# A change to a kernel

A Trainium2 kernel in raw Bass. Each change is traced through the code before it is run; then its result is given, and at the end why.

## The kernel

This version passes the check below. Parts that the changes do not touch are left out, as marked.

~~~python
from collections import deque, namedtuple
from contextlib import ExitStack
import concourse.bass as bass
from concourse import mybir
ALU = mybir.AluOpType
ACT = mybir.ActivationFunctionType
AX = mybir.AxisListType
F32 = mybir.dt.float32
F32R = mybir.dt.float32r
I32 = mybir.dt.int32
P = 128
BANK = 512
RING = 4
TURN_BANKS = 3
QG = 256
PAIRS = 8
GROUPS = 8
CHUNKS = 4
PT_SLOTS = 12
PV_BATCH = 6
SCORE_LEAD = 1.4
PROJ_LEAD = 2
WEIGHTS_FIRST = 5
LN_EPS = 1e-5
MASKED = -2.38e38
LOWEST = -3.4e38
PRIMED = 1
MOD_MIN = 0.25
HOP = 60.0
DRAIN = 180.0
DOUBLING = 3600.0
NEVER = 1e18
Step = namedtuple("Step", "kind key bank use")
def tiles_of(g):
    return 2 * g + 2
def chunks(g):
    return (tiles_of(g) + 3) // 4
def piece(g, r, c):
    tiles = 2 * g + r // 2 + 1
    starts = list(range(0, tiles, BANK // P)) + [tiles]
    if tiles > 1 and tiles % (BANK // P) == 1:
        starts[-2] -= 1
    return starts[c] * P, (starts[c + 1] - starts[c]) * P
def group_before(p, g, n=1):
    i = p * GROUPS + g - n
    return (i // GROUPS, i % GROUPS) if i >= 0 else None
class Plan:
    IN_RING = ("score", "bcast", "out", "proj", "back")
    EMPTIES = {"top": "score", "lo": "proj", "value": "proj", "spread": "bcast", "add": "out", "resid": "back"}
# ... lines 50 to 55 left out
        ends = [(PAIRS - 1, c) for c in range(CHUNKS)]
# ... lines 57 to 87 left out
    KINDS = dict(pe=("score", "turn", "pv", "bcast", "out", "proj", "back"),
                 act=("spread", "hi", "value", "take", "exp"),
                 dve=("norm", "sum", "lo", "add", "resid", "top", "take"))
    FIRST = dict(act=("spread", "hi", "value"), dve=("sum", "norm", "lo"))
    BIAS = dict(act=dict(take=-800.0), dve=dict(take=300.0, add=2000.0))
    def at(self, kind, *key):
        return self.done.get((kind, key), NEVER)
    def ring_free(self):
        u = len(self.uses)
        return self.emptied.get(u - RING, NEVER) if u >= RING else 0.0
# ... lines 98 to 124 left out
                behind = at("turn", past[0], past[1], min((k0 + w) // P, tiles_of(past[1])) - 1)
# ... lines 126 to 141 left out
    def bank_of(self, kind, *key):
        u = self.uses[kind, key]
        return u % RING, u // RING
# ... lines 145 to 167 left out
        bank = use = 0
# ... lines 169 to 180 left out
    def choose(self, engine, now, soon):
        for kind in self.FIRST[engine]:
            if soon.get(kind, NEVER) <= now:
                return kind
        bias = self.BIAS[engine]
        able = [(t + bias.get(kind, 0.0), kind) for kind, t in soon.items() if t <= now]
        return min(able)[1] if able else None
    def choose_pe(self, now, soon):
        def able(kind):
            return soon.get(kind, NEVER) <= now
        def place(kind, steps_in):
            if not self.ahead[kind]:
                return NEVER
            key = self.ahead[kind][0]
            return key[0] * GROUPS + key[1] + steps_in(key)
        score_at = place("score", lambda k: (k[2] * chunks(k[1]) + k[3]) / (4.0 * chunks(k[1])))
        turn_at = place("turn", lambda k: k[2] / float(tiles_of(k[1])))
# ... lines 198 to 217 left out
def adaln_block(nc, x, w_qkv, w_out, Wr, br, W1, b1, W2, b2, c_in, wmod, out):
    _, S, E = x.shape
    _, H, D3 = w_qkv.shape
    D = D3 // 3
    NE, FF, _ = W1.shape
    T = S // P
    NC = S // BANK
    TPC = BANK // P
    FT = FF // P
    Q_SCALE = float(D) ** -0.5
    BODY = 12
    ROUNDS = -(-(T + NE - 1) // BODY)
    SLOTS = ROUNDS * BODY
    CHOSEN = 4
    LOADED = 5
    LOADS = 6
    ROW = E + 1
    IN_SLOTS = 12
    EXPERT = 2 * FF + FT + E
# ... lines 237 to 239 left out
    with ExitStack() as ctx:
        def sb(name, shape, dt=F32):
            return ctx.enter_context(nc.sbuf_tensor(name, shape, dt))
        def sem(name):
            return ctx.enter_context(nc.semaphore(name))
        x_sb = sb("x_sb", [P, T, E])
# ... lines 246 to 255 left out
        accT = sb("accT", [P, S])
# ... lines 257 to 260 left out
        ident = sb("ident", [P, P])
        causal = sb("causal", [P, BANK])
        w1_rows = sb("w1_rows", [P, NE * FT, E])
        after = probs[:].rearrange("p a r s -> p (a r s)")
# ... lines 265 to 267 left out
        chosen = after[:, NE * EXPERT:(NE + CHOSEN) * EXPERT].rearrange(
            "p (s c) -> p s c", s=CHOSEN)
        rows = after[:, (NE + CHOSEN) * EXPERT:(NE + CHOSEN) * EXPERT + T * ROW].rearrange(
            "p (t c) -> p t c", t=T)
        token_nos = sb("token_nos", [P, T], I32)
# ... lines 273 to 288 left out
        stats = sb("stats", [P, T, 6])
        mean_var = sb("mean_var", [P, T, 2])
# ... lines 291 to 294 left out
        rstd = sb("rstd", [P, T])
        sorting = pT[:].rearrange("p s c -> p (s c)")
        sort_end = [0]
        def sort_table(n, width):
            first = sort_end[0]
            sort_end[0] = first + n * width
            return sorting[:, first:first + n * width].rearrange("p (r c) -> p r c", c=width)
# ... lines 302 to 308 left out
        PAD_T, PAD_E = T // 2, NE // 2
# ... lines 310 to 316 left out
        tile_nos = sb("tile_nos", [P, SLOTS + CHOSEN])
        ended = sort_table(SLOTS + CHOSEN, NE)
        expert_f = sb("expert_f", [P, SLOTS + CHOSEN])
        tile_expert = sb("tile_expert", [P, SLOTS + CHOSEN], I32)
        earlier = sb("earlier", [P, P])
        ones = sb("ones", [P, P])
        zeros = sb("zeros", [P, E])
        spare_nos = sb("spare_nos", [P, SLOTS + LOADED, 1], I32)
        x_sorted = nc.dram_tensor("x_sorted", [(SLOTS + LOADED) * P, ROW], F32).ap()
        y_rows = nc.dram_tensor("y_rows", [S + (SLOTS + LOADED) * P, E], F32).ap()
        ps = ctx.enter_context(nc.psum_tensor("ps", [P, 8, BANK], F32))
        ps_ring = ps[:, 0:RING, :]
        ps_turn = ps[:, RING:RING + TURN_BANKS, :]
        ps_o = ps[:, 7, :]
        ps_five = ps[:, 0:5, :]
        ps_two = ps[:, 5:7, :]
# ... lines 333 to 352 left out
        bank_free = [sem(f"bank_free{b}") for b in range(RING)]
# ... lines 354 to 369 left out
        numbered = sem("numbered")
        scattered = sem("scattered")
        zero_made = sem("zero_made")
        zero_stored = sem("zero_stored")
        tile_read = [sem(f"tile_read{k}") for k in range(LOADS)]
        tile_turned = sem("tile_turned")
        loads_begun = sem("loads_begun")
        tile_h_ready = sem("tile_h_ready")
        expert_copied = sem("expert_copied")
        hid_full = sem("hid_full")
        hid_ready = sem("hid_ready")
        y_full = sem("y_full")
        y_taken = sem("y_taken")
        stores_begun = sem("stores_begun")
        y_stored = [sem(f"y_stored{k}") for k in range(4)]
        y_in = [sem(f"y_in{c}") for c in range(NC)]
        out_ready = sem("out_ready")
        out_stored = sem("out_stored")
        x_tiles = x.rearrange("a (t p) e -> p (a t) e", p=P)
        out_tiles = out.rearrange("a (t p) e -> p (a t) e", p=P)
        w_qkv_pairs = w_qkv.rearrange("e (n h) d -> n e h d", h=2)
        w_out_pairs = w_out.rearrange("(n h) d e -> n (h d) e", h=2)
        tile_in = hT[:, 0:IN_SLOTS * ROW].rearrange("p (s c) -> p s c", s=IN_SLOTS)
        tile_hT = v_sb[:, 0:2, :]
        tile_y = v_sb[:, 4:8, :]
        hidT = oT[:].rearrange("p (s f n) -> p s f n", s=4, f=FT)
        y_back = accT[:].rearrange("p (t d) -> p t d", t=T)
        x_sorted_rows = x_sorted.rearrange("(i p) d -> p i d", p=P)
        x_sorted_tiles = x_sorted.rearrange("(i p) d -> i p d", p=P)
        y_tiles = y_rows[0:S, :].rearrange("(t p) d -> p t d", p=P)
        def stored(k):
            return 16 * (k // 4 + 1) + 16
        def own_half(h):
            return slice(D * h, D * h + D)
        block = ctx.enter_context(nc.Block())
        @block.sync
        def _(sp):
            def load_pair(pair):
                for j in range(3):
                    sp.dma_start(w_pair[:, pair % 2, j, :].rearrange("e (h d) -> e h d", h=2),
                                 w_qkv_pairs[pair, :, :, j * D:(j + 1) * D]).then_inc(w_in[pair % 2], 16)
            def load_out(pair):
                sp.dma_start(wo_pair[:, pair % 2, :], w_out_pairs[pair]).then_inc(wo_in[pair % 2], 16)
            for c in range(NC):
                sp.dma_start(x_sb[:, TPC * c:TPC * c + TPC, :],
                             x_tiles[:, TPC * c:TPC * c + TPC, :]).then_inc(x_in[c], 16)
                if c == 0:
                    sp.dma_start(c_col[:], c_in.rearrange("a e -> e a")).then_inc(mod_in, 16)
# ... lines 418 to 422 left out
            sp.dma_start(wr_rows[:], Wr).then_inc(late_in, 16)
            sp.wait_ge(zero_made, 2)
            sp.dma_start(x_sorted_rows[:, :, 0:E],
                         zeros[:].unsqueeze(1).broadcast_to([P, SLOTS + LOADED, E])).then_inc(zero_stored, 16)
            sp.dma_start(x_sorted_rows[:, :, E:ROW].bitcast(I32), spare_nos[:],
                         allow_slow_non_contiguous=True).then_inc(zero_stored, 16)
            sp.dma_start(br_b[:], br.rearrange("(a n) -> a n", a=1).broadcast_to([P, NE])).then_inc(late_in, 16)
            def double_keys(pair, c):
                k_bank, k_use = plan.bank_of("proj", pair, c, 1)
                sp.wait_ge(bank_free[k_bank], k_use + 1)
                cols = slice(c * BANK, (c + 1) * BANK)
                for h in range(2):
                    sp.dma_start(k_split[h][own_half(1 - h), :, cols].bitcast(F32),
                                 k_split[h][own_half(h), :, cols].bitcast(F32)).then_inc(k_doubled[c], 16)
# ... lines 437 to 453 left out
            sp.dma_start(experts[:, :, 2 * FF + FT:EXPERT],
                         b2.rearrange("(a e) d -> a e d", a=1).broadcast_to([P, NE, E])).then_inc(w2_in, 16)
            sp.wait_ge(scattered, 16 * T)
            for k in range(LOADED):
                sp.dma_start(tile_in[:, k, :], x_sorted_tiles[k]).then_inc(tile_read[k], 16)
            with sp.Fori(0, ROUNDS) as rnd:
                for k in range(BODY):
                    sp.wait_ge(tile_turned, rnd * BODY + k + 1)
                    sp.sem_inc(loads_begun, 1)
                    old = k + LOADED - IN_SLOTS
                    old = old if old >= -4 else old + 4
                    sp.wait_ge(y_stored[old % 4], rnd * (16 * BODY // 4) + stored(old))
                    sp.dma_start(tile_in[:, (k + LOADED) % IN_SLOTS, :], x_sorted_tiles[rnd * BODY + k + LOADED]
                                 ).then_inc(tile_read[(k + LOADED) % LOADS], 16)
            for k in range(4):
                sp.wait_ge(y_stored[k], 16 * (SLOTS // 4) + 16)
            for c in range(NC):
                sp.dma_start(y_back[:, TPC * c:TPC * c + TPC, :],
                             y_tiles[:, TPC * c:TPC * c + TPC, :]).then_inc(y_in[c], 16)
            for c in range(NC):
                sp.wait_ge(out_ready, c + 1)
                sp.dma_start(out_tiles[:, TPC * c:TPC * c + TPC, :],
                             y_back[:, TPC * c:TPC * c + TPC, :]).then_inc(out_stored, 16)
            for k in range(LOADS):
                sp.wait_ge(tile_read[k], 16 * (SLOTS // LOADS + (1 if k < LOADED else 0)))
            sp.wait_ge(out_stored, 16 * NC)
        @block.gpsimd
        def _(pool):
            nc.gpsimd.memset(ident[:], 0.0).then_inc(ident_made, 1)
            nc.gpsimd.memset(causal[:], 0.0).then_inc(ident_made, 1)
            nc.gpsimd.iota(expert_no[:], pattern=[[1, NE]], base=-NE, channel_multiplier=0,
                           allow_small_or_imprecise_dtypes=True).then_inc(ident_made, 1)
            nc.gpsimd.iota(steps_of_p[:], pattern=[[P, T]], base=0, channel_multiplier=0,
                           allow_small_or_imprecise_dtypes=True).then_inc(ident_made, 1)
            nc.gpsimd.iota(tile_nos[:], pattern=[[1, SLOTS + CHOSEN]], base=0, channel_multiplier=0,
                           allow_small_or_imprecise_dtypes=True).then_inc(ident_made, 1)
            nc.gpsimd.memset(ones[:], 1.0).then_inc(ident_made, 1)
            pool.wait_ge(ident_made, 6)
            nc.gpsimd.affine_select(out=ident[:], in_=ident[:], compare_op=ALU.not_equal, fill=1.0,
                                    base=0, pattern=[[-1, P]], channel_multiplier=1).then_inc(ident_made, 1)
            nc.gpsimd.affine_select(out=causal[:, BANK - P:], in_=causal[:, BANK - P:], compare_op=ALU.is_ge, fill=MASKED,
                                    base=0, pattern=[[-1, P]], channel_multiplier=1).then_inc(ident_made, 1)
            nc.gpsimd.affine_select(out=earlier[:], in_=ones[:], compare_op=ALU.is_ge, fill=0.0,
                                    base=-1, pattern=[[1, P]], channel_multiplier=-1).then_inc(ident_made, 1)
            nc.gpsimd.iota(token_nos[:], pattern=[[P, T]], base=0, channel_multiplier=1,
                           allow_small_or_imprecise_dtypes=True).then_inc(ident_made, 1)
            nc.gpsimd.memset(zeros[:], 0.0).then_inc(zero_made, 1)
            nc.gpsimd.iota(spare_nos[:], pattern=[[P, SLOTS + LOADED], [0, 1]], base=S, channel_multiplier=1,
                           allow_small_or_imprecise_dtypes=True).then_inc(zero_made, 1)
            pool.wait_ge(zero_made, 2)
            for k in range(4):
                pool.dma_start(y_rows[S + k:S + k + 1, :], zeros[0:1, :]).then_inc(y_stored[k], 16)
            for k in range(4):
                pool.wait_ge(y_stored[k], 16)
            pool.wait_ge(numbered, 1)
            pool.wait_ge(slots_ready, 1)
            pool.wait_ge(zero_stored, 32)
            for t in range(T):
                pool.indirect_dma_start(x_sorted, bass.IndirectOffsetOnAxis(slot[:, t:t + 1], 0),
                                        rows[:, t, :], None).then_inc(scattered, 16)
            with pool.Fori(0, ROUNDS) as rnd:
                for k in range(BODY):
                    pool.wait_ge(y_taken, rnd * BODY + k + 1 + PRIMED)
                    pool.sem_inc(stores_begun, 1)
                    numbers = tile_in[:, k % IN_SLOTS, E:ROW].bitcast(I32)
                    pool.indirect_dma_start(y_rows, bass.IndirectOffsetOnAxis(numbers, 0),
                                            tile_y[:, k % 4, :], None).then_inc(y_stored[k % 4], 16)
        @block.tensor
        def _(pe):
            for primed in (hid_full, y_full):
                pe.sem_inc(primed, PRIMED)
# ... lines 525 to 529 left out
            def turn_tokens(base, tiles):
                for c in range(NC):
                    pe.wait_ge(norm_ready, base + c + 1)
                    if c >= 2:
                        pe.wait_ge(h_ready, base + c - 1)
                    for t in range(TPC):
                        m = pe.transpose(ps_two[:, c % 2, P * t:P * t + P], tiles[:, TPC * c + t, 0:E], ident[:])
                    m.then_inc(turn_full, 1)
            pe.wait_ge(ident_made, 9)
            turn_tokens(0, y_back)
            pe.wait_ge(h_ready, NC)
            for s in plan.pe:
                p, g = s.key[0], s.key[1]
# ... lines 543 to 632 left out
            def turn_weights(first, end):
                for n in range(first, end):
                    if n == NE:
                        pe.wait_ge(w2_in, 32)
                    if n >= 4:
                        pe.wait_ge(w_copied, n - 3)
                    for f in range(FT):
                        e = n % NE
                        w_rows = w1_rows[:, e * FT + f, :] if n < NE else w2_rows[:, e, f * P:(f + 1) * P]
                        m = pe.transpose(ps_five[:, n % 4, P * f:P * f + P], w_rows, ident[:])
                    m.then_inc(w_turned, 1)
# ... lines 644 to 652 left out
            pe.matmul(ps_two[:, 0, 0:T * NE], earlier[:], flat, start=True, stop=True)
            pe.matmul(ps_two[:, 1, 0:T * NE], ones[:], flat, start=True, stop=True).then_inc(sort_full, 1)
            turn_weights(WEIGHTS_FIRST, 2 * NE)
            def turn_tile(k):
                pe.transpose(ps_two[:, k % 2, 0:P], tile_in[:, k % IN_SLOTS, 0:E], ident[:]).then_inc(tile_turned, 1)
            pe.wait_ge(tile_read[0], 16)
            turn_tile(0)
            with pe.Fori(0, ROUNDS) as rnd:
                def turn(k):
                    pe.wait_ge(tile_read[k % LOADS], rnd * (16 * BODY // LOADS) + 16 * (k // LOADS) + 16)
                    pe.wait_ge(tile_h_ready, rnd * BODY + k - 1 + PRIMED)
                    turn_tile(k)
                def hidden(k):
                    pe.wait_ge(tile_h_ready, rnd * BODY + k + 1 + PRIMED)
                    pe.wait_ge(expert_copied, rnd * BODY + k + 1)
                    pe.wait_ge(hid_ready, rnd * BODY + max(0, k - 1) + PRIMED)
                    for f in range(FT):
                        m = pe.matmul(ps_five[:, k % 2, f * P:(f + 1) * P], chosen[:, k % CHOSEN, f * P:(f + 1) * P],
                                      tile_hT[:, k % 2, :], start=True, stop=True)
                    m.then_inc(hid_full, 1)
                def output(k):
                    pe.wait_ge(hid_ready, rnd * BODY + k + 1 + PRIMED)
                    pe.wait_ge(y_taken, rnd * BODY + max(0, k - 1) + PRIMED)
                    for f in range(FT):
                        m = pe.matmul(ps_five[:, 2 + k % 2, 0:E], hidT[:, k % 4, f, :],
                                      chosen[:, k % CHOSEN, FF + f * E:FF + (f + 1) * E], start=(f == 0),
                                      stop=(f == FT - 1))
                    m.then_inc(y_full, 1)
                for k in range(BODY):
                    turn(k + 1)
                    hidden(k)
                    if k >= 2:
                        output(k - 2)
                output(BODY - 2)
                output(BODY - 1)
        @block.scalar
        def _(act):
            for primed in (tile_h_ready, hid_ready):
                act.sem_inc(primed, PRIMED)
            act.wait_ge(mod_in, 32)
            act.activation(c_exp[:], c_col[:], ACT.Exp, scale=-1.0).then_inc(c_exp_done, 1)
            def copy_weights(first, end):
                for n in range(first, end):
                    act.wait_ge(w_turned, n + 1)
                    at = 0 if n < NE else FF
                    act.copy(experts[:, n % NE, at:at + FF], ps_five[:, n % 4, :]).then_inc(w_copied, 1)
            def take_h(base, scale_col, bias_col):
                act.wait_ge(var_ready, base // NC + 1)
                act.activation(std[:], var_eps[:], ACT.Sqrt).then_inc(sqrt_done, 1)
                if base:
                    copy_weights(0, WEIGHTS_FIRST)
                act.wait_ge(mod_done, 1)
                for c in range(NC):
                    act.wait_ge(turn_full, base + c + 1)
                    act.activation(hT[:, c * BANK:(c + 1) * BANK], ps_two[:, c % 2, :], ACT.Identity,
                                   bias=mod[:, bias_col:bias_col + 1],
                                   scale=mod[:, scale_col:scale_col + 1]).then_inc(h_ready, 1)
# ... lines 710 to 749 left out
            def modulate(k):
                act.activation(tile_hT[:, k % 2, :], ps_two[:, k % 2, 0:P], ACT.Identity,
                               bias=mod[:, 3:4], scale=mod[:, 7:8]).then_inc(tile_h_ready, 1)
            act.wait_ge(tile_turned, 1)
            modulate(0)
            with act.Fori(0, ROUNDS) as rnd:
                def rectify(k):
                    act.wait_ge(hid_full, rnd * BODY + k + 1 + PRIMED)
                    act.wait_ge(y_full, rnd * BODY + max(0, k - 3) + PRIMED)
                    for f in range(FT):
                        m = act.activation(hidT[:, k % 4, f, :], ps_five[:, k % 2, f * P:(f + 1) * P], ACT.Relu,
                                           bias=chosen[:, k % CHOSEN, 2 * FF + f:2 * FF + f + 1])
                    m.then_inc(hid_ready, 1)
                for k in range(BODY):
                    act.wait_ge(tile_turned, rnd * BODY + k + 2)
                    act.wait_ge(hid_full, rnd * BODY + k + PRIMED)
                    modulate(k + 1)
                    rectify(k)
        @block.vector
        def _(dve):
            chained = [0]
            def link(ins):
                chained[0] += 1
                ins.then_inc(dve_chain, 1)
                dve.wait_ge(dve_chain, chained[0])
            dve.sem_inc(y_taken, PRIMED)
# ... lines 776 to 779 left out
            def take_stats(tiles, loads=None):
                for t in tiles:
                    if loads and t % TPC == 0:
                        dve.wait_ge(loads[t // TPC], 16)
                    m = dve.bn_stats(stats[:, t, :], x_sb[:, t, :])
                link(m)
                for t in tiles:
                    m = dve.bn_aggr(mean_var[:, t, :], stats[:, t, :])
                link(m)
            def normalise(time, tiles):
                dve.tensor_scalar(var_eps[:], mean_var[:, :, 1], LN_EPS, None, ALU.add).then_inc(var_ready, 1)
                dve.wait_ge(var_ready, time + 1)
                dve.wait_ge(sqrt_done, time + 1)
                link(dve.reciprocal(rough[:], std[:]))
                link(dve.tensor_tensor(newton[:], rough[:], rough[:], ALU.mult))
                link(dve.tensor_tensor(newton[:], newton[:], var_eps[:], ALU.mult))
                link(dve.tensor_scalar(newton[:], newton[:], -0.5, 1.5, ALU.mult, ALU.add))
                link(dve.tensor_tensor(rstd[:], rough[:], newton[:], ALU.mult))
                for t in range(T):
                    m = dve.tensor_scalar(tiles[:, t, 0:E], x_sb[:, t, :], mean_var[:, t, 0:1],
                                          rstd[:, t:t + 1], ALU.subtract, ALU.mult)
                    if t % TPC == TPC - 1:
                        m.then_inc(norm_ready, 1)
            take_stats(range(T), x_in)
            normalise(0, y_back)
# ... lines 805 to 825 left out
            for s in plan.dve:
# ... lines 827 to 894 left out
                elif s.kind == "resid":
# ... lines 896 to 898 left out
                    xs = x_sb[:, TPC * c:TPC * c + TPC, :].rearrange("p t d -> p (t d)")
                    dve.tensor_tensor(xs, ps_ring[:, bank, :], xs, ALU.add).then_inc(bank_free[bank], 1)
                    dve.wait_ge(bank_free[bank], use + 1)
                    take_stats(range(TPC * c, TPC * c + TPC))
            for padded in upto_t:
# ... lines 904 to 907 left out
            dve.tensor_copy(experts[:, :, 2 * FF:2 * FF + FT],
                            ps_five[:, 4, 0:NE * FT].rearrange("p (e f) -> p e f", e=NE))
            dve.tensor_copy(wrT[:], ps_five[:, 4, NE * FT:NE * FT + NE]).then_inc(small_ready, 1)
            normalise(1, rows)
            dve.tensor_copy(rows[:, :, E:ROW].bitcast(I32), token_nos[:].unsqueeze(2)).then_inc(numbered, 1)
# ... lines 913 to 948 left out
            link(dve.tensor_tensor(ended, ends[:, PAD_E:].unsqueeze(1).broadcast_to([P, SLOTS + CHOSEN, NE]),
                                   tile_nos[:].unsqueeze(2).broadcast_to([P, SLOTS + CHOSEN, NE]), ALU.is_le))
            link(dve.tensor_reduce(expert_f[:], ended, AX.X, ALU.add))
            link(dve.tensor_scalar(expert_f[:], expert_f[:], float(NE - 1), None, ALU.min))
            dve.tensor_copy(tile_expert[:], expert_f[:]).then_inc(chosen_known, 1)
            dve.wait_ge(w_copied, 2 * NE)
            dve.wait_ge(w_turned, 2 * NE)
            dve.wait_ge(w2_in, 32)
            dve.wait_ge(chosen_known, 1)
            def copy_expert(i, slot_no):
                expert = dve.value_load(tile_expert[0:1, bass.ds(i, 1)], min_val=0, max_val=NE - 1)
                dve.tensor_copy(chosen[:, slot_no:slot_no + 1, :],
                                experts[:, bass.ds(expert, 1), :]).then_inc(expert_copied, 1)
# ... lines 962 to 968 left out
            with dve.Fori(0, ROUNDS) as rnd:
                for k in range(BODY):
                    dve.wait_ge(y_full, rnd * BODY + k + 1 + PRIMED)
                    dve.wait_ge(y_stored[k % 4], rnd * (16 * BODY // 4) + stored(k - 4))
                    dve.tensor_tensor(tile_y[:, k % 4, :], ps_five[:, 2 + k % 2, 0:E],
                                      chosen[:, k % CHOSEN, 2 * FF + FT:EXPERT], ALU.add).then_inc(y_taken, 1)
                    dve.wait_ge(y_taken, rnd * BODY + k + 1 + PRIMED)
                    copy_expert(rnd * BODY + k + CHOSEN, k % CHOSEN)
            for c in range(NC):
                dve.wait_ge(y_in[c], 16)
                part = y_back[:, TPC * c:TPC * c + TPC, :]
                dve.tensor_tensor(part, part, x_sb[:, TPC * c:TPC * c + TPC, :], ALU.add).then_inc(out_ready, 1)
_INS = ['L0_attn_x', 'L0_attn_w_qkv', 'L0_attn_w_out', 'L0_ffn_Wr', 'L0_ffn_br', 'L0_ffn_W1', 'L0_ffn_b1',
        'L0_ffn_W2', 'L0_ffn_b2', 'L0_c', 'L0_wmod']
_OUTS = [((1, 2048, 128), 'float32')]
def kernel(**inputs):
# ... lines 985 to 990 left out
    for name in _INS:
        a = _np.ascontiguousarray(inputs[name])
        arrays[f"in_{name}_dram"] = a
        args.append(nc.dram_tensor(f"in_{name}_dram", a.shape, _mybir.dt.from_np(a.dtype), kind="ExternalInput").ap())
    for i, (shape, dtype) in enumerate(_OUTS):
        dt = _mybir.dt.from_np(_np.dtype(dtype))
        args.append(nc.dram_tensor(f"out_{i}_dram", shape, dt, kind="ExternalOutput").ap())
# ... lines 998 to 1002 left out
~~~

## The check

Each version is built for the chip and then run in the instruction-level simulator with its race detector on. The run must end, and the outputs must be finite and agree with the reference within bounds. A version can fail by a data race, a semaphore race, a deadlock, NaN or inf, wrong values, a read of memory that it has not written, or a refusal by the build. The simulator fills memory that was never written with NaN and refuses most reads of bytes that still belong to an earlier tile.

## Change 1, to the kernel above

~~~diff
--- before.py
+++ after.py
@@ -24,7 +24,6 @@
 LN_EPS = 1e-5
 MASKED = -2.38e38
 LOWEST = -3.4e38
-PRIMED = 1
 MOD_MIN = 0.25
 HOP = 60.0
 DRAIN = 180.0
@@ -225,14 +224,11 @@
     TPC = BANK // P
     FT = FF // P
     Q_SCALE = float(D) ** -0.5
-    BODY = 12
-    ROUNDS = -(-(T + NE - 1) // BODY)
-    SLOTS = ROUNDS * BODY
+    SLOTS = T + NE - 1
     CHOSEN = 4
-    LOADED = 5
-    LOADS = 6
-    ROW = E + 1
+    MEAN, RSTD, NUMBER, ROW = E, E + 1, E + 2, E + 3
     IN_SLOTS = 12
+    NORMED = 4
     EXPERT = 2 * FF + FT + E
     assert E == P and D == 64 and Q_SCALE == 0.125 and FF == BANK
     plan = Plan()
@@ -242,7 +238,7 @@
             return ctx.enter_context(nc.sbuf_tensor(name, shape, dt))
         def sem(name):
             return ctx.enter_context(nc.semaphore(name))
-        x_sb = sb("x_sb", [P, T, E])
+        x_sb = sb("x_sb", [P, T, ROW])
         hT = sb("hT", [P, S])
         q_split = [sb(f"q_split{h}", [P, S], F32R) for h in range(2)]
         k_split = [sb(f"k_split{h}", [P, 2, S], F32R) for h in range(2)]
@@ -267,7 +263,7 @@
             "p (e f) -> p e f", e=NE)
         chosen = after[:, NE * EXPERT:(NE + CHOSEN) * EXPERT].rearrange(
             "p (s c) -> p s c", s=CHOSEN)
-        rows = after[:, (NE + CHOSEN) * EXPERT:(NE + CHOSEN) * EXPERT + T * ROW].rearrange(
+        rows = after[:, (NE + CHOSEN) * EXPERT:(NE + CHOSEN) * EXPERT + T * E].rearrange(
             "p (t c) -> p t c", t=T)
         token_nos = sb("token_nos", [P, T], I32)
         b1_rows = sb("b1_rows", [NE * FT, P])
@@ -314,16 +310,15 @@
         slot_parts = sort_table(T, NE)
         slot_f = sb("slot_f", [P, T])
         slot = sb("slot", [P, T], I32)
-        tile_nos = sb("tile_nos", [P, SLOTS + CHOSEN])
-        ended = sort_table(SLOTS + CHOSEN, NE)
-        expert_f = sb("expert_f", [P, SLOTS + CHOSEN])
-        tile_expert = sb("tile_expert", [P, SLOTS + CHOSEN], I32)
+        tile_nos = sb("tile_nos", [P, SLOTS])
+        ended = sort_table(SLOTS, NE)
+        expert_f = sb("expert_f", [P, SLOTS])
+        tile_expert = sb("tile_expert", [P, SLOTS], I32)
         earlier = sb("earlier", [P, P])
         ones = sb("ones", [P, P])
-        zeros = sb("zeros", [P, E])
-        spare_nos = sb("spare_nos", [P, SLOTS + LOADED, 1], I32)
-        x_sorted = nc.dram_tensor("x_sorted", [(SLOTS + LOADED) * P, ROW], F32).ap()
-        y_rows = nc.dram_tensor("y_rows", [S + (SLOTS + LOADED) * P, E], F32).ap()
+        zeros = sb("zeros", [P, NUMBER])
+        spare_nos = sb("spare_nos", [P, SLOTS, 1], I32)
+        x_sorted = nc.dram_tensor("x_sorted", [SLOTS * P, ROW], F32).ap()
         ps = ctx.enter_context(nc.psum_tensor("ps", [P, 8, BANK], F32))
         ps_ring = ps[:, 0:RING, :]
         ps_turn = ps[:, RING:RING + TURN_BANKS, :]
@@ -371,34 +366,30 @@
         scattered = sem("scattered")
         zero_made = sem("zero_made")
         zero_stored = sem("zero_stored")
-        tile_read = [sem(f"tile_read{k}") for k in range(LOADS)]
+        tile_read = [sem(f"tile_read{k}") for k in range(IN_SLOTS)]
+        tile_normed = sem("tile_normed")
+        x_summed = sem("x_summed")
         tile_turned = sem("tile_turned")
-        loads_begun = sem("loads_begun")
         tile_h_ready = sem("tile_h_ready")
         expert_copied = sem("expert_copied")
         hid_full = sem("hid_full")
         hid_ready = sem("hid_ready")
         y_full = sem("y_full")
         y_taken = sem("y_taken")
-        stores_begun = sem("stores_begun")
         y_stored = [sem(f"y_stored{k}") for k in range(4)]
-        y_in = [sem(f"y_in{c}") for c in range(NC)]
-        out_ready = sem("out_ready")
-        out_stored = sem("out_stored")
         x_tiles = x.rearrange("a (t p) e -> p (a t) e", p=P)
-        out_tiles = out.rearrange("a (t p) e -> p (a t) e", p=P)
+        out_rows = out.rearrange("a s e -> (a s) e")
         w_qkv_pairs = w_qkv.rearrange("e (n h) d -> n e h d", h=2)
         w_out_pairs = w_out.rearrange("(n h) d e -> n (h d) e", h=2)
         tile_in = hT[:, 0:IN_SLOTS * ROW].rearrange("p (s c) -> p s c", s=IN_SLOTS)
         tile_hT = v_sb[:, 0:2, :]
         tile_y = v_sb[:, 4:8, :]
         hidT = oT[:].rearrange("p (s f n) -> p s f n", s=4, f=FT)
-        y_back = accT[:].rearrange("p (t d) -> p t d", t=T)
+        x_normed = accT[:].rearrange("p (t d) -> p t d", t=T)
+        tile_normal = accT[:, 0:NORMED * E].rearrange("p (s d) -> p s d", s=NORMED)
+        tile_x = accT[:, NORMED * E:(NORMED + 2) * E].rearrange("p (s d) -> p s d", s=2)
         x_sorted_rows = x_sorted.rearrange("(i p) d -> p i d", p=P)
         x_sorted_tiles = x_sorted.rearrange("(i p) d -> i p d", p=P)
-        y_tiles = y_rows[0:S, :].rearrange("(t p) d -> p t d", p=P)
-        def stored(k):
-            return 16 * (k // 4 + 1) + 16
         def own_half(h):
             return slice(D * h, D * h + D)
         block = ctx.enter_context(nc.Block())
@@ -411,7 +402,7 @@
             def load_out(pair):
                 sp.dma_start(wo_pair[:, pair % 2, :], w_out_pairs[pair]).then_inc(wo_in[pair % 2], 16)
             for c in range(NC):
-                sp.dma_start(x_sb[:, TPC * c:TPC * c + TPC, :],
+                sp.dma_start(x_sb[:, TPC * c:TPC * c + TPC, 0:E],
                              x_tiles[:, TPC * c:TPC * c + TPC, :]).then_inc(x_in[c], 16)
                 if c == 0:
                     sp.dma_start(c_col[:], c_in.rearrange("a e -> e a")).then_inc(mod_in, 16)
@@ -422,9 +413,9 @@
             sp.dma_start(b1_rows[:], b1.rearrange("e (f p) -> (e f) p", p=P)).then_inc(late_in, 16)
             sp.dma_start(wr_rows[:], Wr).then_inc(late_in, 16)
             sp.wait_ge(zero_made, 2)
-            sp.dma_start(x_sorted_rows[:, :, 0:E],
-                         zeros[:].unsqueeze(1).broadcast_to([P, SLOTS + LOADED, E])).then_inc(zero_stored, 16)
-            sp.dma_start(x_sorted_rows[:, :, E:ROW].bitcast(I32), spare_nos[:],
+            sp.dma_start(x_sorted_rows[:, :, 0:NUMBER],
+                         zeros[:].unsqueeze(1).broadcast_to([P, SLOTS, NUMBER])).then_inc(zero_stored, 16)
+            sp.dma_start(x_sorted_rows[:, :, NUMBER:ROW].bitcast(I32), spare_nos[:],
                          allow_slow_non_contiguous=True).then_inc(zero_stored, 16)
             sp.dma_start(br_b[:], br.rearrange("(a n) -> a n", a=1).broadcast_to([P, NE])).then_inc(late_in, 16)
             def double_keys(pair, c):
@@ -454,29 +445,13 @@
             sp.dma_start(experts[:, :, 2 * FF + FT:EXPERT],
                          b2.rearrange("(a e) d -> a e d", a=1).broadcast_to([P, NE, E])).then_inc(w2_in, 16)
             sp.wait_ge(scattered, 16 * T)
-            for k in range(LOADED):
-                sp.dma_start(tile_in[:, k, :], x_sorted_tiles[k]).then_inc(tile_read[k], 16)
-            with sp.Fori(0, ROUNDS) as rnd:
-                for k in range(BODY):
-                    sp.wait_ge(tile_turned, rnd * BODY + k + 1)
-                    sp.sem_inc(loads_begun, 1)
-                    old = k + LOADED - IN_SLOTS
-                    old = old if old >= -4 else old + 4
-                    sp.wait_ge(y_stored[old % 4], rnd * (16 * BODY // 4) + stored(old))
-                    sp.dma_start(tile_in[:, (k + LOADED) % IN_SLOTS, :], x_sorted_tiles[rnd * BODY + k + LOADED]
-                                 ).then_inc(tile_read[(k + LOADED) % LOADS], 16)
+            for k in range(SLOTS):
+                if k >= IN_SLOTS:
+                    old = k - IN_SLOTS
+                    sp.wait_ge(y_stored[old % 4], 16 * (old // 4) + 16)
+                sp.dma_start(tile_in[:, k % IN_SLOTS, :], x_sorted_tiles[k]).then_inc(tile_read[k % IN_SLOTS], 16)
             for k in range(4):
-                sp.wait_ge(y_stored[k], 16 * (SLOTS // 4) + 16)
-            for c in range(NC):
-                sp.dma_start(y_back[:, TPC * c:TPC * c + TPC, :],
-                             y_tiles[:, TPC * c:TPC * c + TPC, :]).then_inc(y_in[c], 16)
-            for c in range(NC):
-                sp.wait_ge(out_ready, c + 1)
-                sp.dma_start(out_tiles[:, TPC * c:TPC * c + TPC, :],
-                             y_back[:, TPC * c:TPC * c + TPC, :]).then_inc(out_stored, 16)
-            for k in range(LOADS):
-                sp.wait_ge(tile_read[k], 16 * (SLOTS // LOADS + (1 if k < LOADED else 0)))
-            sp.wait_ge(out_stored, 16 * NC)
+                sp.wait_ge(y_stored[k], 16 * len(range(k, SLOTS, 4)))
         @block.gpsimd
         def _(pool):
             nc.gpsimd.memset(ident[:], 0.0).then_inc(ident_made, 1)
@@ -485,7 +460,7 @@
                            allow_small_or_imprecise_dtypes=True).then_inc(ident_made, 1)
             nc.gpsimd.iota(steps_of_p[:], pattern=[[P, T]], base=0, channel_multiplier=0,
                            allow_small_or_imprecise_dtypes=True).then_inc(ident_made, 1)
-            nc.gpsimd.iota(tile_nos[:], pattern=[[1, SLOTS + CHOSEN]], base=0, channel_multiplier=0,
+            nc.gpsimd.iota(tile_nos[:], pattern=[[1, SLOTS]], base=0, channel_multiplier=0,
                            allow_small_or_imprecise_dtypes=True).then_inc(ident_made, 1)
             nc.gpsimd.memset(ones[:], 1.0).then_inc(ident_made, 1)
             pool.wait_ge(ident_made, 6)
@@ -498,30 +473,21 @@
             nc.gpsimd.iota(token_nos[:], pattern=[[P, T]], base=0, channel_multiplier=1,
                            allow_small_or_imprecise_dtypes=True).then_inc(ident_made, 1)
             nc.gpsimd.memset(zeros[:], 0.0).then_inc(zero_made, 1)
-            nc.gpsimd.iota(spare_nos[:], pattern=[[P, SLOTS + LOADED], [0, 1]], base=S, channel_multiplier=1,
+            nc.gpsimd.iota(spare_nos[:], pattern=[[P, SLOTS], [0, 1]], base=S, channel_multiplier=1,
                            allow_small_or_imprecise_dtypes=True).then_inc(zero_made, 1)
-            pool.wait_ge(zero_made, 2)
-            for k in range(4):
-                pool.dma_start(y_rows[S + k:S + k + 1, :], zeros[0:1, :]).then_inc(y_stored[k], 16)
-            for k in range(4):
-                pool.wait_ge(y_stored[k], 16)
             pool.wait_ge(numbered, 1)
             pool.wait_ge(slots_ready, 1)
             pool.wait_ge(zero_stored, 32)
             for t in range(T):
                 pool.indirect_dma_start(x_sorted, bass.IndirectOffsetOnAxis(slot[:, t:t + 1], 0),
-                                        rows[:, t, :], None).then_inc(scattered, 16)
-            with pool.Fori(0, ROUNDS) as rnd:
-                for k in range(BODY):
-                    pool.wait_ge(y_taken, rnd * BODY + k + 1 + PRIMED)
-                    pool.sem_inc(stores_begun, 1)
-                    numbers = tile_in[:, k % IN_SLOTS, E:ROW].bitcast(I32)
-                    pool.indirect_dma_start(y_rows, bass.IndirectOffsetOnAxis(numbers, 0),
-                                            tile_y[:, k % 4, :], None).then_inc(y_stored[k % 4], 16)
+                                        x_sb[:, t, :], None).then_inc(scattered, 16)
+            for k in range(SLOTS):
+                pool.wait_ge(y_taken, k + 1)
+                numbers = tile_in[:, k % IN_SLOTS, NUMBER:ROW].bitcast(I32)
+                pool.indirect_dma_start(out_rows, bass.IndirectOffsetOnAxis(numbers, 0), tile_y[:, k % 4, :], None,
+                                        bounds_check=S - 1, oob_is_err=False).then_inc(y_stored[k % 4], 16)
         @block.tensor
         def _(pe):
-            for primed in (hid_full, y_full):
-                pe.sem_inc(primed, PRIMED)
             pe.wait_ge(silu_done, 1)
             for j in range(6):
                 pe.matmul(ps_o[:, j:j + 1], wmod_sb[:, E * j:E * j + E], c_silu[:], start=True, stop=True)
@@ -533,10 +499,10 @@
                     if c >= 2:
                         pe.wait_ge(h_ready, base + c - 1)
                     for t in range(TPC):
-                        m = pe.transpose(ps_two[:, c % 2, P * t:P * t + P], tiles[:, TPC * c + t, 0:E], ident[:])
+                        m = pe.transpose(ps_two[:, c % 2, P * t:P * t + P], tiles[:, TPC * c + t, :], ident[:])
                     m.then_inc(turn_full, 1)
             pe.wait_ge(ident_made, 9)
-            turn_tokens(0, y_back)
+            turn_tokens(0, x_normed)
             pe.wait_ge(h_ready, NC)
             for s in plan.pe:
                 p, g = s.key[0], s.key[1]
@@ -654,41 +620,39 @@
             pe.matmul(ps_two[:, 1, 0:T * NE], ones[:], flat, start=True, stop=True).then_inc(sort_full, 1)
             turn_weights(WEIGHTS_FIRST, 2 * NE)
             def turn_tile(k):
-                pe.transpose(ps_two[:, k % 2, 0:P], tile_in[:, k % IN_SLOTS, 0:E], ident[:]).then_inc(tile_turned, 1)
-            pe.wait_ge(tile_read[0], 16)
+                pe.wait_ge(tile_normed, k + 1)
+                if k >= 2:
+                    pe.wait_ge(tile_h_ready, k - 1)
+                pe.transpose(ps_two[:, k % 2, 0:P], tile_normal[:, k % NORMED, :], ident[:]).then_inc(tile_turned, 1)
+            def hidden(k):
+                pe.wait_ge(tile_h_ready, k + 1)
+                pe.wait_ge(expert_copied, k + 1)
+                if k >= 2:
+                    pe.wait_ge(hid_ready, k - 1)
+                for f in range(FT):
+                    m = pe.matmul(ps_five[:, k % 2, f * P:(f + 1) * P], chosen[:, k % CHOSEN, f * P:(f + 1) * P],
+                                  tile_hT[:, k % 2, :], start=True, stop=True)
+                m.then_inc(hid_full, 1)
+            def output(k):
+                pe.wait_ge(hid_ready, k + 1)
+                if k >= 2:
+                    pe.wait_ge(y_taken, k - 1)
+                for f in range(FT):
+                    m = pe.matmul(ps_five[:, 2 + k % 2, 0:E], hidT[:, k % 4, f, :],
+                                  chosen[:, k % CHOSEN, FF + f * E:FF + (f + 1) * E], start=(f == 0),
+                                  stop=(f == FT - 1))
+                m.then_inc(y_full, 1)
             turn_tile(0)
-            with pe.Fori(0, ROUNDS) as rnd:
-                def turn(k):
-                    pe.wait_ge(tile_read[k % LOADS], rnd * (16 * BODY // LOADS) + 16 * (k // LOADS) + 16)
-                    pe.wait_ge(tile_h_ready, rnd * BODY + k - 1 + PRIMED)
-                    turn_tile(k)
-                def hidden(k):
-                    pe.wait_ge(tile_h_ready, rnd * BODY + k + 1 + PRIMED)
-                    pe.wait_ge(expert_copied, rnd * BODY + k + 1)
-                    pe.wait_ge(hid_ready, rnd * BODY + max(0, k - 1) + PRIMED)
-                    for f in range(FT):
-                        m = pe.matmul(ps_five[:, k % 2, f * P:(f + 1) * P], chosen[:, k % CHOSEN, f * P:(f + 1) * P],
-                                      tile_hT[:, k % 2, :], start=True, stop=True)
-                    m.then_inc(hid_full, 1)
-                def output(k):
-                    pe.wait_ge(hid_ready, rnd * BODY + k + 1 + PRIMED)
-                    pe.wait_ge(y_taken, rnd * BODY + max(0, k - 1) + PRIMED)
-                    for f in range(FT):
-                        m = pe.matmul(ps_five[:, 2 + k % 2, 0:E], hidT[:, k % 4, f, :],
-                                      chosen[:, k % CHOSEN, FF + f * E:FF + (f + 1) * E], start=(f == 0),
-                                      stop=(f == FT - 1))
-                    m.then_inc(y_full, 1)
-                for k in range(BODY):
-                    turn(k + 1)
-                    hidden(k)
-                    if k >= 2:
-                        output(k - 2)
-                output(BODY - 2)
-                output(BODY - 1)
+            for k in range(SLOTS):
+                if k + 1 < SLOTS:
+                    turn_tile(k + 1)
+                hidden(k)
+                if k >= 2:
+                    output(k - 2)
+            output(SLOTS - 2)
+            output(SLOTS - 1)
         @block.scalar
         def _(act):
-            for primed in (tile_h_ready, hid_ready):
-                act.sem_inc(primed, PRIMED)
             act.wait_ge(mod_in, 32)
             act.activation(c_exp[:], c_col[:], ACT.Exp, scale=-1.0).then_inc(c_exp_done, 1)
             def copy_weights(first, end):
@@ -748,23 +712,24 @@
             take_h(NC, 7, 3)
             copy_weights(WEIGHTS_FIRST, 2 * NE)
             def modulate(k):
+                act.wait_ge(tile_turned, k + 1)
+                if k >= 2:
+                    act.wait_ge(hid_full, k - 1)
                 act.activation(tile_hT[:, k % 2, :], ps_two[:, k % 2, 0:P], ACT.Identity,
                                bias=mod[:, 3:4], scale=mod[:, 7:8]).then_inc(tile_h_ready, 1)
-            act.wait_ge(tile_turned, 1)
+            def rectify(k):
+                act.wait_ge(hid_full, k + 1)
+                if k >= 4:
+                    act.wait_ge(y_full, k - 3)
+                for f in range(FT):
+                    m = act.activation(hidT[:, k % 4, f, :], ps_five[:, k % 2, f * P:(f + 1) * P], ACT.Relu,
+                                       bias=chosen[:, k % CHOSEN, 2 * FF + f:2 * FF + f + 1])
+                m.then_inc(hid_ready, 1)
             modulate(0)
-            with act.Fori(0, ROUNDS) as rnd:
-                def rectify(k):
-                    act.wait_ge(hid_full, rnd * BODY + k + 1 + PRIMED)
-                    act.wait_ge(y_full, rnd * BODY + max(0, k - 3) + PRIMED)
-                    for f in range(FT):
-                        m = act.activation(hidT[:, k % 4, f, :], ps_five[:, k % 2, f * P:(f + 1) * P], ACT.Relu,
-                                           bias=chosen[:, k % CHOSEN, 2 * FF + f:2 * FF + f + 1])
-                    m.then_inc(hid_ready, 1)
-                for k in range(BODY):
-                    act.wait_ge(tile_turned, rnd * BODY + k + 2)
-                    act.wait_ge(hid_full, rnd * BODY + k + PRIMED)
+            for k in range(SLOTS):
+                if k + 1 < SLOTS:
                     modulate(k + 1)
-                    rectify(k)
+                rectify(k)
         @block.vector
         def _(dve):
             chained = [0]
@@ -772,7 +737,6 @@
                 chained[0] += 1
                 ins.then_inc(dve_chain, 1)
                 dve.wait_ge(dve_chain, chained[0])
-            dve.sem_inc(y_taken, PRIMED)
             dve.wait_ge(c_exp_done, 1)
             link(dve.tensor_scalar(c_den[:], c_exp[:], 1.0, None, ALU.add))
             link(dve.reciprocal(c_rec[:], c_den[:]))
@@ -781,7 +745,7 @@
                 for t in tiles:
                     if loads and t % TPC == 0:
                         dve.wait_ge(loads[t // TPC], 16)
-                    m = dve.bn_stats(stats[:, t, :], x_sb[:, t, :])
+                    m = dve.bn_stats(stats[:, t, :], x_sb[:, t, 0:E])
                 link(m)
                 for t in tiles:
                     m = dve.bn_aggr(mean_var[:, t, :], stats[:, t, :])
@@ -796,12 +760,12 @@
                 link(dve.tensor_scalar(newton[:], newton[:], -0.5, 1.5, ALU.mult, ALU.add))
                 link(dve.tensor_tensor(rstd[:], rough[:], newton[:], ALU.mult))
                 for t in range(T):
-                    m = dve.tensor_scalar(tiles[:, t, 0:E], x_sb[:, t, :], mean_var[:, t, 0:1],
+                    m = dve.tensor_scalar(tiles[:, t, :], x_sb[:, t, 0:E], mean_var[:, t, 0:1],
                                           rstd[:, t:t + 1], ALU.subtract, ALU.mult)
                     if t % TPC == TPC - 1:
                         m.then_inc(norm_ready, 1)
             take_stats(range(T), x_in)
-            normalise(0, y_back)
+            normalise(0, x_normed)
             dve.wait_ge(mod_full, 1)
             link(dve.tensor_copy(mod[:, 0:6], ps_o[:, 0:6]))
             dve.tensor_copy(gb_raw, ps_o[:, E:2 * E])
@@ -896,8 +860,8 @@
                     c = s.key[1]
                     bank, use = plan.bank_of("back", p, c)
                     dve.wait_ge(bank_full[bank], use + 1)
-                    xs = x_sb[:, TPC * c:TPC * c + TPC, :].rearrange("p t d -> p (t d)")
-                    dve.tensor_tensor(xs, ps_ring[:, bank, :], xs, ALU.add).then_inc(bank_free[bank], 1)
+                    xs = x_sb[:, TPC * c:TPC * c + TPC, 0:E]
+                    dve.tensor_tensor(xs, ps_ring[:, bank, :].rearrange("p (t d) -> p t d", t=TPC), xs, ALU.add).then_inc(bank_free[bank], 1)
                     dve.wait_ge(bank_free[bank], use + 1)
                     take_stats(range(TPC * c, TPC * c + TPC))
             for padded in upto_t:
@@ -909,7 +873,9 @@
                             ps_five[:, 4, 0:NE * FT].rearrange("p (e f) -> p e f", e=NE))
             dve.tensor_copy(wrT[:], ps_five[:, 4, NE * FT:NE * FT + NE]).then_inc(small_ready, 1)
             normalise(1, rows)
-            dve.tensor_copy(rows[:, :, E:ROW].bitcast(I32), token_nos[:].unsqueeze(2)).then_inc(numbered, 1)
+            dve.tensor_copy(x_sb[:, :, MEAN], mean_var[:, :, 0])
+            dve.tensor_copy(x_sb[:, :, RSTD], rstd[:])
+            dve.tensor_copy(x_sb[:, :, NUMBER].bitcast(I32), token_nos[:]).then_inc(numbered, 1)
             dve.wait_ge(logits_full, 1)
             dve.wait_ge(late_in, 16 * 4)
             link(dve.tensor_tensor(logits, ps_o[:, 0:T * NE].rearrange("p (t n) -> p t n", t=T),
@@ -946,8 +912,8 @@
             link(dve.tensor_tensor(slot_parts, slot_parts, onehot, ALU.mult))
             link(dve.tensor_reduce(slot_f[:], slot_parts, AX.X, ALU.add))
             dve.tensor_copy(slot[:], slot_f[:]).then_inc(slots_ready, 1)
-            link(dve.tensor_tensor(ended, ends[:, PAD_E:].unsqueeze(1).broadcast_to([P, SLOTS + CHOSEN, NE]),
-                                   tile_nos[:].unsqueeze(2).broadcast_to([P, SLOTS + CHOSEN, NE]), ALU.is_le))
+            link(dve.tensor_tensor(ended, ends[:, PAD_E:].unsqueeze(1).broadcast_to([P, SLOTS, NE]),
+                                   tile_nos[:].unsqueeze(2).broadcast_to([P, SLOTS, NE]), ALU.is_le))
             link(dve.tensor_reduce(expert_f[:], ended, AX.X, ALU.add))
             link(dve.tensor_scalar(expert_f[:], expert_f[:], float(NE - 1), None, ALU.min))
             dve.tensor_copy(tile_expert[:], expert_f[:]).then_inc(chosen_known, 1)
@@ -966,18 +932,29 @@
             link(m)
             for i in range(CHOSEN):
                 copy_expert(i, i)
-            with dve.Fori(0, ROUNDS) as rnd:
-                for k in range(BODY):
-                    dve.wait_ge(y_full, rnd * BODY + k + 1 + PRIMED)
-                    dve.wait_ge(y_stored[k % 4], rnd * (16 * BODY // 4) + stored(k - 4))
-                    dve.tensor_tensor(tile_y[:, k % 4, :], ps_five[:, 2 + k % 2, 0:E],
-                                      chosen[:, k % CHOSEN, 2 * FF + FT:EXPERT], ALU.add).then_inc(y_taken, 1)
-                    dve.wait_ge(y_taken, rnd * BODY + k + 1 + PRIMED)
-                    copy_expert(rnd * BODY + k + CHOSEN, k % CHOSEN)
-            for c in range(NC):
-                dve.wait_ge(y_in[c], 16)
-                part = y_back[:, TPC * c:TPC * c + TPC, :]
-                dve.tensor_tensor(part, part, x_sb[:, TPC * c:TPC * c + TPC, :], ALU.add).then_inc(out_ready, 1)
+            def normalise_tile(k):
+                if k >= NORMED:
+                    dve.wait_ge(tile_turned, k - NORMED + 1)
+                dve.wait_ge(tile_read[k % IN_SLOTS], 16 * (k // IN_SLOTS) + 16)
+                row = tile_in[:, k % IN_SLOTS, :]
+                dve.tensor_scalar(tile_normal[:, k % NORMED, :], row[:, 0:E], row[:, MEAN:MEAN + 1],
+                                  row[:, RSTD:RSTD + 1], ALU.subtract, ALU.mult).then_inc(tile_normed, 1)
+            for k in range(NORMED):
+                normalise_tile(k)
+            for k in range(SLOTS):
+                if k + NORMED < SLOTS:
+                    normalise_tile(k + NORMED)
+                dve.tensor_tensor(tile_x[:, k % 2, :], tile_in[:, k % IN_SLOTS, 0:E],
+                                  chosen[:, k % CHOSEN, 2 * FF + FT:EXPERT], ALU.add).then_inc(x_summed, 1)
+                dve.wait_ge(y_full, k + 1)
+                if k >= 4:
+                    dve.wait_ge(y_stored[k % 4], 16 * (k // 4))
+                dve.wait_ge(x_summed, k + 1)
+                dve.tensor_tensor(tile_y[:, k % 4, :], ps_five[:, 2 + k % 2, 0:E], tile_x[:, k % 2, :],
+                                  ALU.add).then_inc(y_taken, 1)
+                if k + CHOSEN < SLOTS:
+                    dve.wait_ge(y_taken, k + 1)
+                    copy_expert(k + CHOSEN, k % CHOSEN)
 _INS = ['L0_attn_x', 'L0_attn_w_qkv', 'L0_attn_w_out', 'L0_ffn_Wr', 'L0_ffn_br', 'L0_ffn_W1', 'L0_ffn_b1',
         'L0_ffn_W2', 'L0_ffn_b2', 'L0_c', 'L0_wmod']
 _OUTS = [((1, 2048, 128), 'float32')]
~~~

### Trace

1. Hunks in order.
- `PRIMED`, `BODY`, `ROUNDS`, `LOADED`, `LOADS` go. `SLOTS = T + NE - 1`. `ROW` becomes E+3 = 131, with MEAN 128, RSTD 129, NUMBER 130.
- `x_sb` becomes [P, 16, 131]. `rows` is E wide. `tile_nos`, `ended`, `expert_f`, `tile_expert`, `spare_nos` and `x_sorted` shrink, `zeros` is 130 wide, and `y_rows` goes.
- Semaphores: `tile_read` 6 to 12, plus `tile_normed` and `x_summed`; `loads_begun`, `stores_begun`, `y_in` (4), `out_ready` and `out_stored` go.
- `accT` gains the views `x_normed`, `tile_normal` (columns 0:512) and `tile_x` (512:768).
- SP: zero fill and loads unrolled, final reload and store removed. Pool: scatters `x_sb`, then stores directly into `out_rows` with a bounds check.
- PE, ACT: unrolled, first-trip guards replace priming; transposes read `tile_normal`.
- DVE: x slices, MEAN/RSTD/NUMBER columns, `normalise_tile`, `tile_x`, and no closing add.

2. Sizes. `tile_in` takes 12 * 131 = 1572 columns of the 2048 in `hT`. `x_sb` grows by 192 bytes and `zeros` by 8, while the four tables shrink, so growth is near 100 bytes per partition and the total cannot be formed. Semaphores: +8, -8, net 0. NE is not printed; the schedule is run with NE = 8, so SLOTS = 23.

3. Are 23 tiles enough? The sum of ceil(n/128) over 8 experts with 2048 tokens is at most floor((2048 + 8*127)/128) = 23. In general it is at most T + NE - 1, so every slot number lies in `x_sorted`.

4. Who writes the new columns? MEAN and RSTD copies read `mean_var` and `rstd`, both linked. NUMBER is copied last with `.then_inc(numbered, 1)`, and that queue is strict FIFO, so its completion covers the two before it. Pool waits `numbered`, `slots_ready` and `zero_stored` 32 before it reads `x_sb[:, t, :]`. Columns 0:E come from the loads and from `resid`. All 131 are written. Nothing printed writes `x_sb` afterwards.

5. Padding rows: columns 0 to 129 are zero, column 130 is a number from 2048 up. `zero_made` 2 precedes both SP stores. Normalising gives (0 - 0) * 0 = 0, finite. At the store `bounds_check=S - 1, oob_is_err=False` drops numbers from 2048 up. Every token has one slot, so each output row is written once, with no repeat within one DMA or between DMAs. Do the stores in flight conflict? Their real rows are disjoint, and the removed stores to `y_rows` had the same form.

6. Loads. k = 0..11 follow `scattered` 256. Those scatters follow `slots_ready`, whose value derives from logits that PE computed from `hT`, so the old `hT` readers are finished. k = 12: `old` = 0, waits `y_stored[0]` 16. k = 22: `old` = 10, waits `y_stored[2]` 48, the third store (2, 6, 10). Store 0 follows `y_taken` 1, which follows DVE's `x_summed` 1 wait, so every reader of slot 0 (normalise, `tile_x`, index column) is done. Load 12 also increments `tile_read[0]` only after DVE passed its 16 wait; that semaphore has one DMA in flight at a time.

7. Stores. Can stores 0 and 4 mix on `y_stored[0]`? DVE at k = 4 waits 16 * 1 before `tile_y` 4, so store 4 is issued only after store 0 landed. At k = 22 it waits 80 on `y_stored[2]`: stores 2, 6, 10, 14, 18. The SP end waits are 96, 96, 96, 80; counts 6+6+6+5 = 23. The run does not end before the output lands, and nothing still needs the removed reload.

8. DVE hazards on `tile_x`, two slots. In trips 19 to 22 the `y_taken` wait is skipped. Does `tile_x` 21 overwrite slot 1 while `tile_y` 19 reads it? Trip 20 waits `x_summed` 21, the completion of `tile_x` 20, which was issued after `tile_y` 19 on the FIFO engine. That line closes it; trip 19's `x_summed` 20 does so for `tile_x` 20 against `tile_y` 18. The read-after-write inside a trip has its own `dve.wait_ge(x_summed, k + 1)`; by the Trainium skill's Vector engine page, the automatic DRAIN after every DVE op does not make it safe.

9. `tile_x` reads `chosen[k % 4]` before the trip's `y_full` wait, earlier than the old add did. Has DVE seen `copy_expert` finish? Trip 0: `normalise_tile(4)` waits `tile_turned` 1, which needs `tile_normed` 1, issued after all four initial copies. Trip 4: trip 3 waited `y_full` 4; PE issues output(3) in its trip 5, after hidden(5) with `expert_copied` 6, which covers copy 4. Trip 22: trip 21 waited `y_full` 22, and output(21) comes after hidden(22), which waited `expert_copied` 23. The read is ordered throughout.

10. `tile_normal`, four slots: `normalise_tile(4)` waits `tile_turned` 1, and k = 22 waits 19, so transpose k-4 is finished. The `accT` overlay: its printed late use was `y_back`, now gone. Attention's uses feed `back`, whose banks DVE waits for in `resid` before reaching here; the exact `back` and `add` lines are left out.

11. PSUM. turn k writes bank 5 + k%2 after `tile_h_ready` k-1, the modulate of k-2. turns 0 and 1 wait `tile_normed`, by which time DVE has passed the sort results that filled those banks. hidden k uses bank k%2 after `hid_ready` k-1; output k uses bank 2 + k%2 after `y_taken` k-1. For k < 2 the former users are weight copies; DVE waited `w_copied` before `expert_copied`. ACT: `tile_hT` waits `hid_full` k-1 (hidden k-2), `hidT` waits `y_full` k-3 (output k-4). Slots agree.

12. Deadlock? DVE in trip k needs `y_full` k+1. PE reaches output(k) after turn(k+3), needing `tile_normed` k+4 (k+5 issued), and hidden(k+2), needing `expert_copied` k+3 (k+4 done). Trip 8 needs load 12, which needs store 0, done since trip 0. End: PE trip 22 makes no turn, then output 20, 21, 22; DVE trip 22 waits `y_full` 23. Total 23. No cycle.

13. Operands. `normalise_tile` takes SBUF input and two fp32 [P, 1] scalars. `tile_y` has one PSUM input. `resid` pairs [P, 4, 128] with [P, 4, 128]. `x_sb[:, :, NUMBER].bitcast(I32)` keeps 4-byte elements, and its strided [P, 16] matches `token_nos`. The transposes take 128 columns.

14. Values: output is x + b2 + W2 part, the old y_rows + x in another order; mean and rstd travel with their row.

15. No fault follows. The riskiest access is `tile_x` reading `chosen` and reusing two slots in the tail, closed by `dve.wait_ge(x_summed, k + 1)` and the preceding `y_full`. What remains is unprinted lines and the builder's handling of the bounds-checked scatter. The forecast is a pass.

Verdict before the run: it passes the check (chance of passing: 83 in 100).

### Result

The version passed the check. It also gave the right result on a Trainium2 chip.

## Why change 1 passed

A near version failed with a data race:

~~~text
RaceCondition: Single-core race (core 0)
WRITE(accT) without proper synchronization with prior op READ(accT) which is PE instruction #5228, but this WRITE is only synchronized with PE instructions through #5227.
Prior Instruction I-8130 :  PE Matmult wait:S[tile_normed]>=1 out=[dt.float32@ps_set+2560:[[4096, 128], [1, 128]]] in=[dt.float32@ident_set:[[128, 128], [1, 128]], dt.float32@accT_set:[[2048, 128], [1, 128]]] start_tensor_calc=True stop_tensor_calc=True is_transpose=True tile_size=(128, 128) tile_position=(0, 0)  update:S[tile_turned]++1
[cut]
~~~

From that version to this one:

~~~diff
--- before.py
+++ after.py
@@ -934,4 +934,6 @@
                 copy_expert(i, i)
             def normalise_tile(k):
+                if k >= NORMED:
+                    dve.wait_ge(tile_turned, k - NORMED + 1)
                 dve.wait_ge(tile_read[k % IN_SLOTS], 16 * (k // IN_SLOTS) + 16)
                 row = tile_in[:, k % IN_SLOTS, :]
~~~

The easiest break is the four-slot `tile_normal` ring. `normalise_tile(4)` runs at the top of DVE's trip 0 and writes slot 0, which the transpose of tile 0 reads. The wait on `tile_read[4]` says nothing about that PE read. `dve.wait_ge(tile_turned, k - NORMED + 1)` does: at k = 4 it waits for 1, the completion of `turn_tile(0)`. The rule, from the code, is that reuse of a slot must follow its reader four tiles earlier.

The near version lacks exactly this wait. Its message names PE's Matmult I-8130, `wait:S[tile_normed]>=1`, `is_transpose=True`, reading `accT` at its start and writing `ps` at 2560 = 5 * 512, bank 5. That is `turn_tile(0)`. The racing write is cut off; it is likely `normalise_tile(4)`. From k = 5 on, the write is already ordered: trip k-4 follows the wait `y_full` k-4 of trip k-5, and PE issues output(k-5) after turn(k-2), past turn(k-4). So the write at k = 4, in trip 0, is the only one that needs the added line.

The same wait also orders trip 0's `tile_x` read of `chosen` behind the initial expert copies, through `tile_normed` 1. This version also gave the right result on a Trainium2 chip; no chip result is given for the near version.

The trace in hindsight. The forecast was right. Step 10 decided it: `normalise_tile(4)` waits `tile_turned` 1 and k = 22 waits 19, both correct on recount. Step 9 rightly found a second duty of that wait. Step 5 has one false phrase: "the removed stores to `y_rows` had the same form". Those had no `bounds_check` and also wrote the padding rows. The waits and counts of steps 6, 7, 8, 11 and 12 recount correctly. Steps 6 and 10 lean on left-out attention lines, step 5 on left-out sorting lines for one slot per token, and the schedule on NE = 8, which is not printed. The pass settles the doubts about the bounds-checked scatter, space and left-out lines for the simulator, and the chip run gave the right values.

To carry over. When normalised tiles move into a small ring filled ahead of the loop, check the first write that reuses a slot against that slot's reader on the other engine; waits that order later trips may not yet have run before it.
